# A change to a kernel

A Trainium2 kernel in Tile for eight cores. Each change is traced through the code before it is run; then its result is given, and at the end why.

## The inputs

From the reference program:

~~~python
kernel_name = 'mk_recurrent_d1_jaxref_r2_12dc44'
~~~

The reference program's inputs, by name, type and shape, before any split over the cores:

~~~text
L0_attn_x: bfloat16 [4, 1024, 1024]
L0_attn_qkv_w: bfloat16 [3072, 1024]
L0_attn_qkv_norm_w: bfloat16 [1024]
L0_attn_proj_w: bfloat16 [1024, 1024]
L0_attn_proj_norm_w: bfloat16 [1024]
L0_attn_norm_w: bfloat16 [1024]
L0_attn_s: bfloat16 [16]
L0_ffn_weight: bfloat16 [1024, 1024]
L0_ffn_bias: bfloat16 [1024]
~~~

## The kernel

This version passes the check below. Lines that stand in the diff are not repeated here, as marked.

~~~python
import concourse.bass as bass
from concourse import mybir
from concourse.libnrt import (
    PhysicalAddress,
    get_dma_mask_from_physical,
    logical_to_physical_core_id,
)
from concourse.kernels.custom_comms.operand import DstId, remote_transfer
from concourse.masks import make_identity
F32 = mybir.dt.float32
BF = mybir.dt.bfloat16
U16 = mybir.dt.uint16
ALU = mybir.AluOpType
AF = mybir.ActivationFunctionType
AX = mybir.AxisListType
ET = mybir.EngineType
EPS32 = 1.1920928955078125e-07
NSTEP = 8
def input_shard_spec():
    hg = ("core_b", "hbm")
    return {
        "L0_attn_x": ("core_a", None, None),
        "L0_attn_proj_w": (hg, None),
        "L0_attn_norm_w": (hg,),
        "L0_attn_proj_norm_w": (hg,),
        "L0_attn_s": (hg,),
        "L0_ffn_weight": (hg, None),
        "L0_ffn_bias": (hg,),
    }
def _peers(arm):
    first = arm.logical - arm.logical % 8
    phys = [
        logical_to_physical_core_id(first + r, arm.node_id_4, trn_type="TRN2")
        for r in range(8)
    ]
    return arm.logical % 8, phys
def _split(me, dsts, total):
    per, taken, out = total // len(dsts), 0, []
    for d in dsts:
        free = get_dma_mask_from_physical(me, d) & ~taken
        mine = [e for e in range(16) if free >> e & 1][:per]
        assert len(mine) == per
        m = sum(1 << e for e in mine)
        taken |= m
        out.append(m)
    return out
def kernel(tc, ins, outs):
    with tc.manual_schedule():
        _body(tc, ins, outs)
def _body(tc, ins, outs):
    nc = tc.nc
    x = ins["L0_attn_x"]
    qkv_w = ins["L0_attn_qkv_w"]
    proj_w = ins["L0_attn_proj_w"]
    ffn_w = ins["L0_ffn_weight"]
    out = outs[0]
    V, S, G, T = nc.vector, nc.scalar, nc.gpsimd, nc.tensor
    pools = []
    def pool(**kw):
        p = tc.tile_pool(**kw)
        pools.append(p)
# ... lines 62 to 71 stand in the diff
    psM = pool(name="psM", bufs=2, space=bass.MemoryType.PSUM)
    psS = pool(name="psS", bufs=2, space=bass.MemoryType.PSUM)
# ... lines 74 to 98 stand in the diff
    nc.scalar.dma_start(out=vec[0:8, :], in_=ins["L0_attn_qkv_norm_w"][:].rearrange("(k p) -> k p", p=128))
# ... lines 100 to 105 stand in the diff
    V.memset(onesb[:], 1.0)
    mhalf = sb([128, 4], F32, "mhalf")
    V.memset(mhalf[:], -0.5)
    ident = sb([128, 128], BF, "ident")
    make_identity(nc, ident[:])
    iota_t = sb([128, 128], F32, "iota_t")
    G.iota(iota_t[:], pattern=[[1, 128]], base=0, channel_multiplier=0, allow_small_or_imprecise_dtypes=True)
    diff = sb([128, 128], F32, "diff")
    G.iota(diff[:], pattern=[[1, 128]], base=0, channel_multiplier=-1, allow_small_or_imprecise_dtypes=True)
# ... lines 115 to 137 stand in the diff
            V.bn_stats(out=st[:, i, :], in_=xt[rnd, bb][:, i * 512:(i + 1) * 512])
        mv = small.tile([128, 2], F32, name="mv")
        V.bn_aggr(out=mv[:], in_=st[:])
        a = small.tile([128, 2], F32, name="xa")
        V.tensor_scalar(out=a[:, 0:1], in0=mv[:, 1:2], scalar1=1.0 + EPS32, scalar2=EPS32 * 1e-5, op0=ALU.mult, op1=ALU.add)
        V.tensor_scalar(out=a[:, 1:2], in0=mv[:, 1:2], scalar1=1e-5, scalar2=None, op0=ALU.add)
        ap = small.tile([128, 2], F32, name="xap")
        G.tensor_tensor(out=ap[:], in0=a[:], in1=mhalf[:, 0:2], op=ALU.pow)
        return mv, a, ap
    def ln_apply(rnd, bb, stats):
        mv, a, ap = stats
        h = hpool.tile([128, 1024], BF, name="h")
# ... lines 150 to 160 stand in the diff
        for k in range(8):
# ... lines 162 to 216 stand in the diff
    V.tensor_scalar(out=s_neg[:], in0=cps[:, 0, 0, 0:4], scalar1=-1.0, scalar2=None, op0=ALU.mult)
    sc_neg = sb([128, 2], F32, "sc_neg")
    sv = s_neg[:].rearrange("p (a b) -> p a b", b=2)
    V.tensor_copy(out=sc_neg[0:64, :], in_=sv[0:64, :, 0])
    V.tensor_copy(out=sc_neg[64:128, :], in_=sv[64:128, :, 1])
    lamq = sb([128, 2, 128], BF, "lamq")
    lamT = sb([128, 2], F32, "lamT")
    mask = sb([128, 4, 128], F32, "mask")
    lamr = sb([128, 4], F32, "lamr")
    for h in range(4):
        S.activation(out=mask[:, h, :], in_=diff[:], func=AF.Exp, scale=s_neg[:, h:h + 1])
    for p in range(2):
# ... lines 229 to 286 stand in the diff
        G.memset(t[:], 0.0)
        QB.append(t)
        t = sb([128, 2, 4, 128], BF, "VP%d" % i)
        G.memset(t[:], 0.0)
        VP.append(t)
        t = sb([128, 2, 2, 128], BF, "SB%d" % i)
# ... lines 293 to 359 stand in the diff
        qv = qb[:].rearrange("q p b h t -> q (p b) h t")
        V.tensor_copy(out=qv[0:64, :, 0, :], in_=pv[0:64])
        S.copy(out=qv[64:128, :, 1, :], in_=pv[64:128])
# ... lines 363 to 386 stand in the diff
            for p in range(2):
                T.matmul(ps[:, 2 * p:2 * p + 2, :], lhsT=kt[:, p, bb * 128:(bb + 1) * 128],
                         rhs=qb[:, p, bb, :, :], start=True, stop=True)
            sps.append(ps)
        if not last:
            kps = psT.tile([128, 8, 128], BF, name="psT")
            for bb in range(2):
                for p in range(2):
                    T.transpose(kps[:, bb * 2 + p, :], kt[:, p, bb * 128:(bb + 1) * 128], ident[:])
        st["pr"] = []
        for bb in range(2):
            pm = work.tile([128, 4, 128], BF, name="pm", bufs=3)
            V.tensor_tensor(out=pm[:], in0=sps[bb][:], in1=mask[:], op=ALU.mult)
            st["pr"].append(pm)
        if not last:
            kr = work.tile([128, 2, 4, 64], BF, name="kr")
# ... lines 403 to 419 stand in the diff
        for bb in range(2):
            for p in range(2):
                rhs = bass.AP(vp.tensor, vp[:].offset + bb * 512 + p * 256, [vp[:].ap[0], [192, 2], [1, 64]])
                T.matmul(kvp[:, bb, p, :], lhsT=kr[:, bb, 2 * p:2 * p + 2, :].rearrange("q h d -> q (h d)"),
                         rhs=rhs, start=True, stop=True)
# ... lines 425 to 437 stand in the diff
            sl = slice(64 * hh, 64 * hh + 64)
            kvs = kvp[sl, :, :, 64 * hh:64 * hh + 64]
            if c == 0:
                V.tensor_copy(out=s_new[sl], in_=kvs)
            else:
                V.tensor_tensor(out=s_new[sl], in0=kvs, in1=st["dec"][sl], op=ALU.add)
    def kv_post(c):
        s_new, sb_new = S32[c % 2], SB[c % 2]
        for hh in range(2):
            sl = slice(64 * hh, 64 * hh + 64)
            G.tensor_copy(out=sb_new[sl, :, :, 64 * hh:64 * hh + 64], in_=s_new[sl])
        dec = small.tile([128, 2, 2, 64], F32, name="dec", bufs=2)
        G.tensor_tensor(out=dec[:], in0=s_new[:], in1=lamT[:].unsqueeze(1).unsqueeze(3).to_broadcast([128, 2, 2, 64]),
                        op=ALU.mult)
        st["dec"] = dec
    def stats_mm(c):
        sq = st["sq"]
        sps = psS.tile([128, 2, 2], F32, name="sc")
        for bb in range(2):
            for p in range(2):
                T.matmul(sps[:, bb, :], lhsT=sq[:, p, bb, :], rhs=stw[:, p, :], start=p == 0, stop=p == 1)
        spf = sps[:].rearrange("q b s -> q (b s)")
        ysend = st["ysend"]
# ... lines 461 to 477 stand in the diff
        fs = small.tile([128, 2], F32, name="fs")
        for bb in range(2):
            V.tensor_scalar(out=fs[:, bb:bb + 1], in0=hT[c][bb][:, 1024:1025], scalar1=1.0, scalar2=None, op0=ALU.mult)
            V.scalar_tensor_tensor(out=fs[:, bb:bb + 1], in0=hT[c][bb][:, 1025:1026], scalar=fs[:, bb:bb + 1],
                                   in1=meff[:, 1:2], op0=ALU.add, op1=ALU.mult)
        zf = work.tile([128, 2, 256], F32, name="zf")
# ... lines 484 to 601 stand in the diff
~~~

## The check

Each version is built for the chip and then run in the instruction-level simulator with its race detector on. The run must end, and the outputs must be finite and agree with the reference within bounds. A version can fail by a data race, a semaphore race, a deadlock, NaN or inf, wrong values, a read of memory that it has not written, or a refusal by the build. The simulator fills memory that was never written with NaN and refuses most reads of bytes that still belong to an earlier tile. Tile gives a tile its slot at its first write; tiles of one tag take their slots in the order in which the code first writes them, while other ready work may be reordered; a deadlock over slots is found when the kernel is built.

## Change 1, to the kernel above

~~~diff
--- before.py
+++ after.py
@@ -62,10 +62,11 @@
         return p.__enter__()
     const = pool(name="const", bufs=1)
     wpool = pool(name="wpool", bufs=1)
-    xin = pool(name="xin", bufs=4)
+    xin = pool(name="xin", bufs=1)
     hpool = pool(name="hpool", bufs=2)
     small = pool(name="small", bufs=4)
     zpool = pool(name="zpool", bufs=2)
+    wkeep = pool(name="wkeep", bufs=1)
     wtmp_cm = tc.tile_pool(name="wtmp", bufs=1)
     wtmp = wtmp_cm.__enter__()
     psT = pool(name="psT", bufs=2, space=bass.MemoryType.PSUM)
@@ -74,25 +75,9 @@
     psO = pool(name="psO", bufs=1, space=bass.MemoryType.PSUM)
     def sb(shape, dt=F32, name=None):
         return const.tile(shape, dt, name=name)
-    hg = nc.sync.partition_id() % 4
-    xt = {}
-    def load_x(rnd, bb):
-        t = xin.tile([128, 1024], BF, name="xt")
-        nc.sync.dma_start(out=t[:], in_=x[bb, bass.ds(hg * 128 + rnd * 512, 128), :])
-        xt[rnd, bb] = t
-    wn = [wtmp.tile([128, 2, 1024], BF, name="wn%d" % j) for j in range(5)]
-    def load_qkv(j):
-        nc.sync.dma_start(out=wn[j][:],
-                          in_=qkv_w[bass.ds(hg * 256 + j * 1024, 256), :].rearrange("(a p) d -> p a d", p=128))
-    load_x(0, 0)
-    load_qkv(0)
-    load_qkv(1)
-    load_qkv(2)
-    load_x(0, 1)
-    nc.sync.dma_start(out=wn[3][:], in_=ffn_w[:, :].rearrange("(a p) d -> p a d", p=128))
-    nc.sync.dma_start(out=wn[4][:], in_=proj_w[:, :].rearrange("(a p) d -> p a d", p=128))
-    load_x(1, 0)
-    load_x(1, 1)
+    wn = [(wtmp if j < 3 else wkeep).tile([128, 2, 1024], BF, name="wn%d" % j) for j in range(5)]
+    ffn_v = ffn_w[:, :].rearrange("(a p) d -> p a d", p=128)
+    nc.scalar.dma_start(out=wn[3][:, 0, :], in_=ffn_v[:, 0, :])
     s_row = sb([1, 4], BF, "s_row")
     nc.scalar.dma_start(out=s_row[:], in_=ins["L0_attn_s"][:].unsqueeze(0))
     vec = sb([12, 128], BF, "vec")
@@ -100,6 +85,24 @@
     nc.scalar.dma_start(out=vec[8:10, :], in_=ins["L0_attn_norm_w"][:].rearrange("(k p) -> k p", p=128))
     nc.scalar.dma_start(out=vec[10:12, :], in_=ins["L0_attn_proj_norm_w"][:].rearrange("(k p) -> k p", p=128))
     bias_bc = sb([128, 256], BF, "bias_bc")
+    hg = nc.sync.partition_id() % 4
+    xt = {}
+    def load_x(rnd, bb):
+        t = xin.tile([128, 1024], BF, name="xt%d" % bb)
+        nc.sync.dma_start(out=t[:], in_=x[bb, bass.ds(hg * 128 + rnd * 512, 128), :])
+        xt[rnd, bb] = t
+    def load_qkv(j):
+        nc.sync.dma_start(out=wn[j][:],
+                          in_=qkv_w[bass.ds(hg * 256 + j * 1024, 256), :].rearrange("(a p) d -> p a d", p=128))
+    load_x(0, 0)
+    nc.sync.dma_start(out=wn[3][:, 1, :], in_=ffn_v[:, 1, :])
+    load_qkv(0)
+    load_qkv(1)
+    load_x(0, 1)
+    load_qkv(2)
+    nc.sync.dma_start(out=bias_bc[:], in_=ins["L0_ffn_bias"][:].partition_broadcast(128))
+    bg_v = nc.vector.partition_id() // 4
+    bg_s = nc.scalar.partition_id() // 4
     ones = sb([128, 128], F32, "ones")
     V.memset(ones[:], 1.0)
     onesb = sb([128, 128], BF, "onesb")
@@ -115,23 +118,54 @@
     rev = sb([128, 1], F32, "rev")
     G.iota(rev[:], pattern=[[1, 1]], base=128, channel_multiplier=-1, allow_small_or_imprecise_dtypes=True)
     V.tensor_scalar(out=diff[:], in0=diff[:], scalar1=0.0, scalar2=None, op0=ALU.max)
-    mallA = sb([1, 8, 2], F32, "mallA")
-    mallB = sb([1, 8, 2], F32, "mallB")
+    mall = [sb([1, 8, 2], F32, "mall%d" % i) for i in range(3)]
     hT = [[wpool.tile([128, 1028], BF, name="hT%d_%d" % (c, bb)) for bb in range(2)] for c in range(NSTEP)]
-    yall = [sb([128, 4, 520], BF, "yall%d" % c) for c in range(NSTEP)]
+    LAST = NSTEP - 1
+    yall = [sb([128, 4, 520], BF, "yall%d" % c) for c in range(LAST)]
+    yl = [sb([128, 4, 264], BF, "yl%d" % bb) for bb in range(2)]
     dpool = pool(name="dpool", bufs=1, space=bass.MemoryType.DRAM)
-    obuf = [sb([128, 8, 2, 256], BF, "obuf%d" % c) if c >= NSTEP - 2 else dpool.tile([4, 128, 1024], BF, name="obuf%d" % c)
-            for c in range(NSTEP)]
+    obuf = [dpool.tile([4, 128, 1024], BF, name="obuf%d" % c) for c in range(LAST)]
+    ol = [sb([128, 8, 256], BF, "ol%d" % bb) for bb in range(2)]
     groups = [list(range(8))]
+    nsem = [3, 2 * NSTEP, NSTEP + 1, NSTEP + 1, 3 + 4 + 2 * (NSTEP + 1)]
     col = tc.collective(
-        replica_groups=groups, sems=2 + 4 * NSTEP,
-        shared_outs=[mallA[:], mallB[:]] + [t[:] for h in hT for t in h] + [t[:] for t in yall] + [t[:] for t in obuf])
+        replica_groups=groups, sems=sum(nsem),
+        shared_outs=[t[:] for t in mall] + [t[:] for h in hT for t in h] + [t[:] for t in yall + yl + obuf + ol])
     cc = col.__enter__()
-    sems = list(cc.sems)
-    sem_a, sem_b = sems[0:2]
-    sem_h = [sems[2 + 2 * c:4 + 2 * c] for c in range(NSTEP)]
-    sem_y = sems[2 + 2 * NSTEP:2 + 3 * NSTEP]
-    sem_o = sems[2 + 3 * NSTEP:]
+    free_sems = list(cc.sems)
+    def take(n):
+        r = free_sems[:n]
+        del free_sems[:n]
+        return r
+    sem_m = take(3)
+    sem_h = [take(2) for c in range(NSTEP)]
+    sem_y = take(NSTEP + 1)
+    sem_o = take(NSTEP + 1)
+    unsettled = {}
+    def sent(key, slot, n, src):
+        unsettled[key] = (slot, n, src)
+    def settle(key):
+        if key in unsettled:
+            slot, n, src = unsettled.pop(key)
+            cc.wait_inc(slot, n, acquire_for_writing=[src], block_collective=True)
+    def mean_send(i, src):
+        (slot,) = take(1)
+        inc = cc.remote_dma_broadcast_einops(mall[i][:], src, remote_sem=sem_m[i], repeat="R p f -> S p R f", local_sem=slot)
+        sent(("m", i), slot, nc.gpsimd.remote_dma_broadcast_local_sem_inc, src)
+        cc.wait_inc(sem_m[i], inc, acquire=[mall[i][:]])
+    def group_send(key, src, dst_of, sem_of):
+        (slot,) = take(1)
+        for arm in tc.SwitchCoreId([ET.Pool], n=256):
+            r, phys = _peers(arm)
+            me, g0 = phys[r], r - r % 4
+            dsts = phys[g0:g0 + 4]
+            tr = []
+            for d, m in zip(dsts, _split(me, dsts, 16)):
+                pa = PhysicalAddress.from_phys(d)
+                tr.append(remote_transfer(dst_ids=[DstId(rid=pa.rid, pnc=pa.pnc)], dma_engine_mask=m,
+                                          remote_sem=sem_of(r % 4).sem, src=src, dst=dst_of(r % 4)))
+            cc.remote_dma_fused(tr, local_sem=slot)
+        sent(key, slot, 16, src)
     def ln_stats(rnd, bb):
         st = small.tile([128, 2, 6], F32, name="st")
         for i in range(2):
@@ -150,11 +184,11 @@
         V.tensor_scalar(out=h[:], in0=xt[rnd, bb][:], scalar1=mv[:, 0:1], scalar2=ap[:, 0:1],
                         op0=ALU.subtract, op1=ALU.mult)
         hs = hpool.tile([128, 1028], BF, name="hsend")
-        ic = small.tile([128, 1], F32, name="xic")
-        V.tensor_scalar(out=ic[:], in0=ap[:, 1:2], scalar1=a[:, 0:1], scalar2=ap[:, 0:1], op0=ALU.mult, op1=ALU.mult)
-        V.tensor_copy(out=hs[:, 1024:1025], in_=ic[:])
-        V.tensor_tensor(out=hs[:, 1025:1026], in0=ic[:], in1=hs[:, 1024:1025], op=ALU.subtract)
-        G.memset(hs[:, 1026:1028], 0.0)
+        ic = small.tile([128, 2], F32, name="xic")
+        V.tensor_scalar(out=ic[:, 0:1], in0=ap[:, 1:2], scalar1=a[:, 0:1], scalar2=ap[:, 0:1], op0=ALU.mult, op1=ALU.mult)
+        V.tensor_copy(out=hs[:, 1024:1025], in_=ic[:, 0:1])
+        V.tensor_tensor(out=hs[:, 1025:1026], in0=ic[:, 0:1], in1=hs[:, 1024:1025], op=ALU.subtract)
+        V.memset(hs[:, 1026:1028], 0.0)
         return h, hs
     def h_transpose(h):
         ps = psT.tile([128, 8, 128], BF, name="psT")
@@ -162,55 +196,59 @@
             T.transpose(ps[:, k, :], h[:, k * 128:(k + 1) * 128], ident[:])
         return ps
     def send_h(rnd, bb, hs):
-        for arm in tc.SwitchCoreId([ET.Pool], n=256):
-            r, phys = _peers(arm)
-            me, g0 = phys[r], r - r % 4
-            dsts = phys[g0:g0 + 4]
-            c = r % 4 + 4 * rnd
-            tr = []
-            for d, m in zip(dsts, _split(me, dsts, 16)):
-                pa = PhysicalAddress.from_phys(d)
-                tr.append(remote_transfer(dst_ids=[DstId(rid=pa.rid, pnc=pa.pnc)], dma_engine_mask=m,
-                                          remote_sem=sem_h[c][bb].sem, src=hs[:], dst=hT[c][bb][:]))
-            cc.remote_dma_fused(tr)
+        group_send(("h", rnd, bb), hs[:], lambda g: hT[g + 4 * rnd][bb][:], lambda g: sem_h[g + 4 * rnd][bb])
         for g in range(4):
             cc.wait_inc(sem_h[g + 4 * rnd][bb], 4, acquire=[hT[g + 4 * rnd][bb][:]])
-    wT = [wpool.tile([128, 8, 256], BF, name="wT%d" % j) for j in range(5)]
+    wq = wpool.tile([128, 8, 256], BF, name="wq")
+    wkv = wpool.tile([128, 8, 512], BF, name="wkv")
+    wf = wpool.tile([128, 8, 256], BF, name="wf")
+    wp = wpool.tile([128, 8, 256], BF, name="wp")
+    wT = [wq[:], wkv[:, :, 0:256], wkv[:, :, 256:512], wf[:], wp[:]]
     wabs = {}
     def w_and(j):
-        t = wtmp.tile([128, 2048], BF, name="wabs", bufs=2)
-        V.tensor_scalar(out=t[:].bitcast(U16), in0=wn[j][:].rearrange("p a d -> p (a d)").bitcast(U16),
+        t = wkeep.tile([128, 1024], BF, name="wabs", bufs=2)
+        V.tensor_scalar(out=t[:].bitcast(U16), in0=wn[j][:, bass.ds(bg_v, 1), :].rearrange("p a d -> p (a d)").bitcast(U16),
                         scalar1=0x7FFF, scalar2=None, op0=ALU.bitwise_and)
         wabs[j] = t
     def w_sum(j, dst, first, last):
-        for i in range(16):
+        for i in range(8):
             T.matmul(dst, lhsT=wabs[j][:, i * 128:(i + 1) * 128], rhs=onesb[:, 0:1],
-                     start=first and i == 0, stop=last and i == 15)
+                     start=first and i == 0, stop=last and i == 7)
     def w_tr(j, a):
         ps = psT.tile([128, 8, 128], BF, name="psT")
         for k in range(8):
             T.transpose(ps[:, k, :], wn[j][:, a, k * 128:(k + 1) * 128], ident[:])
         return ps
     def w_ev(j, a, ps, eng):
+        dst = wT[j][:, :, a * 128:(a + 1) * 128]
         if eng is S:
-            S.copy(out=wT[j][:, :, a * 128:(a + 1) * 128], in_=ps[:])
+            S.copy(out=dst, in_=ps[:])
         else:
-            V.tensor_copy(out=wT[j][:, :, a * 128:(a + 1) * 128], in_=ps[:])
-    def w_q1(j, inv, eng):
-        z = zpool.tile([128, 8, 256], BF, name="z")
-        if eng is S:
-            S.activation(out=z[:], in_=wT[j][:], func=AF.Copy, scale=inv, bias=192.0)
-        else:
-            V.tensor_scalar(out=z[:], in0=wT[j][:], scalar1=inv, scalar2=192.0, op0=ALU.mult, op1=ALU.add)
-        return z
-    def w_q2(j, z, nw):
-        V.tensor_scalar(out=z[:], in0=z[:], scalar1=-192.0, scalar2=-1.0, op0=ALU.add, op1=ALU.max)
-        if nw is None:
-            V.tensor_scalar(out=wT[j][:], in0=z[:], scalar1=1.0, scalar2=None, op0=ALU.min)
-        else:
-            for k in range(8):
-                V.tensor_scalar(out=wT[j][:, k, :], in0=z[:, k, :], scalar1=1.0, scalar2=nw[:, k:k + 1],
-                                op0=ALU.min, op1=ALU.mult)
+            V.tensor_copy(out=dst, in_=ps[:])
+    def z_act(z, w, inv):
+        S.activation(out=z, in_=w, func=AF.Copy, scale=inv, bias=192.0)
+    def z_dve(z, w, inv):
+        V.tensor_scalar(out=z, in0=w, scalar1=inv, scalar2=192.0, op0=ALU.mult, op1=ALU.add)
+    def z_low(z):
+        V.tensor_scalar(out=z, in0=z, scalar1=-192.0, scalar2=-1.0, op0=ALU.add, op1=ALU.max)
+    def z_high(w, z):
+        V.tensor_scalar(out=w, in0=z, scalar1=1.0, scalar2=None, op0=ALU.min)
+    def z_high_nw(w, z, nw):
+        for k in range(8):
+            V.tensor_scalar(out=w[:, k, :], in0=z[:, k, :], scalar1=1.0, scalar2=nw[:, k:k + 1], op0=ALU.min, op1=ALU.mult)
+    def new_z():
+        return zpool.tile([128, 8, 512], BF, name="z")
+    def mean_in2(i):
+        ps = psS.tile([128, 16], F32, name="sc")
+        T.matmul(ps[:], lhsT=ones[0:1, :], rhs=mall[i][:].rearrange("p r f -> p (r f)"), start=True, stop=True)
+        tot = sb([128, 2], F32, "tot%d" % i)
+        V.tensor_reduce(out=tot[:], in_=ps[:].rearrange("p (r f) -> p f r", f=2), axis=AX.X, op=ALU.add)
+        return tot
+    def mean_in(i, lo):
+        T.matmul(pacc[:, lo:lo + 16], lhsT=ones[0:1, :], rhs=mall[i][:].rearrange("p r f -> p (r f)"), start=True, stop=True)
+        tot = sb([128, 2], F32, "tot%d" % i)
+        V.tensor_reduce(out=tot[:], in_=pacc[:, lo:lo + 16].rearrange("p (r f) -> p f r", f=2), axis=AX.X, op=ALU.add)
+        return tot
     cps = psO.tile([128, 2, 2, 128], F32, name="ops")
     T.matmul(cps[:, 0, 0, 0:4], lhsT=onesb[0:1, :], rhs=s_row[:], start=True, stop=True)
     s_neg = sb([128, 4], F32, "s_neg")
@@ -229,58 +267,77 @@
         S.activation(out=lamq[:, p, :], in_=iota_t[:], func=AF.Exp, scale=sc_neg[:, p:p + 1])
     S.activation(out=lamT[:], in_=sc_neg[:], func=AF.Exp, scale=128.0)
     S.activation(out=lamr[:], in_=s_neg[:], func=AF.Exp, scale=rev[:, 0:1])
+    pacc = psO.tile([128, 512], F32, name="kvps")
+    meff = sb([128, 3], F32, "meff")
+    minv = sb([128, 3], F32, "minv")
+    msend = [sb([1, 2], F32, "msend%d" % i) for i in range(3)]
+    part = sb([128, 4], F32, "part")
+    for t in msend:
+        V.memset(t[:], 0.0)
+    f0 = w_tr(3, 0)
+    w_ev(3, 0, f0, V)
     st00 = ln_stats(0, 0)
-    w_and(0)
-    pacc = psO.tile([128, 512], F32, name="kvps")
-    q0 = w_tr(0, 0)
-    q1 = w_tr(0, 1)
-    w_sum(0, pacc[:, 0:1], True, False)
-    w_ev(0, 0, q0, V)
+    f1 = w_tr(3, 1)
+    w_ev(3, 1, f1, S)
+    w_and(3)
+    w_sum(3, pacc[:, 1:2], True, True)
     h00, hs00 = ln_apply(0, 0, st00)
+    V.tensor_copy(out=part[:, 1:2], in_=pacc[:, 1:2])
     hp = h_transpose(h00)
-    w_ev(0, 1, q1, V)
+    T.matmul(cps[0:1, 0, 1, 1:2], lhsT=part[:, 1:2], rhs=ones[:, 0:1], start=True, stop=True)
+    V.tensor_copy(out=msend[1][:, 0:1], in_=cps[0:1, 0, 1, 1:2])
+    mean_send(1, msend[1][:])
     V.tensor_copy(out=hs00[:, 0:1024], in_=hp[:].rearrange("p k t -> p (k t)"))
     send_h(0, 0, hs00)
-    G.affine_select(out=mask[:], in_=mask[:], pattern=[[0, 4], [1, 128]], compare_op=ALU.is_ge,
-                    fill=0.0, base=0, channel_multiplier=-1)
-    wsumK = sb([128, 1], F32, "wsumK")
-    wjunk = zpool.tile([128, 8, 256], BF, name="z")
-    S.activation(out=wjunk[:].rearrange("p k f -> p (k f)"), in_=wn[1][:].rearrange("p a d -> p (a d)"), func=AF.Abs,
-                 accum_out=wsumK[:])
-    k0 = w_tr(1, 0)
-    w_ev(1, 0, k0, S)
-    w_and(2)
-    w_sum(2, pacc[:, 0:1], False, True)
-    part = sb([128, 2], F32, "part")
-    V.tensor_copy(out=part[:, 0:1], in_=pacc[:, 0:1])
-    T.matmul(cps[0:1, 0, 1, 0:1], lhsT=part[:, 0:1], rhs=ones[:, 0:1], start=True, stop=False)
-    T.matmul(cps[0:1, 0, 1, 0:1], lhsT=wsumK[:], rhs=ones[:, 0:1], start=False, stop=True)
-    msA = sb([1, 2], F32, "msA")
-    V.memset(msA[:], 0.0)
-    V.tensor_copy(out=msA[:, 0:1], in_=cps[0:1, 0, 1, 0:1])
-    inc = cc.remote_dma_broadcast_einops(mallA[:], msA[:], remote_sem=sem_a, repeat="R p f -> S p R f")
-    cc.wait_inc(sem_a, inc, acquire=[mallA[:]])
+    wsumQ = sb([128, 1], F32, "wsumQ")
+    wjunk = zpool.tile([128, 8, 512], BF, name="z")
+    S.activation(out=wjunk[:, 0:2, :].rearrange("p k f -> p (k f)"),
+                 in_=wn[0][:, bass.ds(bg_s, 1), :].rearrange("p a d -> p (a d)"), func=AF.Abs, accum_out=wsumQ[:])
+    q0 = w_tr(0, 0)
+    w_ev(0, 0, q0, S)
+    w_and(1)
+    w_sum(1, pacc[:, 0:1], True, False)
     vps = psS.tile([128, 12], BF, name="sc")
     T.transpose(vps[:], vec[:], ident[0:12, 0:12])
     vcol = sb([128, 12], F32, "vcol")
     V.tensor_copy(out=vcol[:], in_=vps[:])
     nwq32, nwo32 = vcol[:, 0:8], vcol[:, 8:10]
-    stw = sb([128, 2, 2], BF, "stw")
-    V.memset(stw[:], 1.0)
-    V.tensor_tensor(out=stw[:, :, 1], in0=nwo32, in1=nwo32, op=ALU.mult)
-    nwy = sb([128, 2], F32, "nwy")
-    V.tensor_tensor(out=nwy[:], in0=nwo32, in1=vcol[:, 10:12], op=ALU.mult)
     st01 = ln_stats(0, 1)
-    k1 = w_tr(1, 1)
-    w_ev(1, 1, k1, S)
-    v0 = w_tr(2, 0)
-    w_ev(2, 0, v0, V)
-    v1 = w_tr(2, 1)
-    w_ev(2, 1, v1, S)
+    totF = mean_in(1, 32)
+    V.tensor_scalar(out=meff[:, 1:2], in0=totF[:, 0:1], scalar1=1.0 / (1024 * 1024), scalar2=None, op0=ALU.mult)
+    V.tensor_scalar(out=minv[:, 1:2], in0=meff[:, 1:2], scalar1=1e-10, scalar2=None, op0=ALU.add)
+    V.reciprocal(out=minv[:, 1:2], in_=minv[:, 1:2])
+    z = new_z()
+    zf_ = z[:, :, 0:256]
+    z_dve(zf_, wf[:], minv[:, 1:2])
+    z_low(zf_)
+    z_high(wf[:], zf_)
+    w_and(2)
+    w_sum(2, pacc[:, 0:1], False, True)
     h01, hs01 = ln_apply(0, 1, st01)
     hp = h_transpose(h01)
+    V.tensor_copy(out=part[:, 0:1], in_=pacc[:, 0:1])
+    T.matmul(cps[0:1, 0, 1, 0:1], lhsT=part[:, 0:1], rhs=ones[:, 0:1], start=True, stop=False)
+    T.matmul(cps[0:1, 0, 1, 0:1], lhsT=wsumQ[:], rhs=ones[:, 0:1], start=False, stop=True)
+    V.tensor_copy(out=msend[0][:, 0:1], in_=cps[0:1, 0, 1, 0:1])
+    mean_send(0, msend[0][:])
     V.tensor_copy(out=hs01[:, 0:1024], in_=hp[:].rearrange("p k t -> p (k t)"))
     send_h(0, 1, hs01)
+    q1 = w_tr(0, 1)
+    w_ev(0, 1, q1, S)
+    for j in (1, 2):
+        for a in range(2):
+            ps = w_tr(j, a)
+            w_ev(j, a, ps, S)
+    load_x(1, 1)
+    nc.sync.dma_start(out=wn[4][:], in_=proj_w[:, :].rearrange("(a p) d -> p a d", p=128))
+    load_x(1, 0)
+    xs = wpool.tile([128, 2, NSTEP, 256], BF, name="xs")
+    for bb in range(2):
+        nc.sync.dma_start(out=xs[:, bb, :, :],
+                          in_=x[bb].rearrange("(c p) d -> p c d", p=128)[:, :, bass.ds(hg * 256, 256)])
+    G.affine_select(out=mask[:], in_=mask[:], pattern=[[0, 4], [1, 128]], compare_op=ALU.is_ge,
+                    fill=0.0, base=0, channel_multiplier=-1)
     QB, VP, SB = [], [], []
     for i in range(2):
         t = sb([128, 2, 2, 2, 128], BF, "QB%d" % i)
@@ -293,67 +350,22 @@
         G.memset(t[:], 0.0)
         SB.append(t)
     S32 = [sb([128, 2, 2, 64], F32, "S32_%d" % i) for i in range(2)]
-    f0 = w_tr(3, 0)
-    w_ev(3, 0, f0, S)
-    f1 = w_tr(3, 1)
-    w_ev(3, 1, f1, S)
-    meff = sb([128, 3], F32, "meff")
-    minv = sb([128, 3], F32, "minv")
-    T.matmul(pacc[:, 16:32], lhsT=ones[0:1, :], rhs=mallA[:].rearrange("p r f -> p (r f)"), start=True, stop=True)
-    totA = sb([128, 2], F32, "totA")
-    V.tensor_reduce(out=totA[:], in_=pacc[:, 16:32].rearrange("p (r f) -> p f r", f=2), axis=AX.X, op=ALU.add)
-    V.tensor_scalar(out=meff[:, 0:1], in0=totA[:, 0:1], scalar1=0.5 / (3072 * 1024), scalar2=1e-5, op0=ALU.mult, op1=ALU.max)
-    V.reciprocal(out=minv[:, 0:1], in_=meff[:, 0:1])
-    z = w_q1(0, minv[:, 0:1], V)
-    zk = w_q1(1, minv[:, 0:1], S)
-    w_q2(0, z, nwq32)
-    zv = w_q1(2, minv[:, 0:1], S)
-    w_q2(1, zk, nwq32)
-    nc.scalar.dma_start(out=bias_bc[:], in_=ins["L0_ffn_bias"][:].partition_broadcast(128))
-    xs = wpool.tile([128, 2, NSTEP, 256], BF, name="xs")
-    for bb in range(2):
-        nc.sync.dma_start(out=xs[:, bb, :, :],
-                          in_=x[bb].rearrange("(c p) d -> p c d", p=128)[:, :, bass.ds(hg * 256, 256)])
+    stw = sb([128, 2, 2], BF, "stw")
+    G.memset(stw[:], 1.0)
+    G.tensor_tensor(out=stw[:, :, 1], in0=nwo32, in1=nwo32, op=ALU.mult)
+    nwy = sb([128, 2], F32, "nwy")
+    G.tensor_tensor(out=nwy[:], in0=nwo32, in1=vcol[:, 10:12], op=ALU.mult)
     cst = sb([128, 4], F32, "cst")
-    def startup_fp():
-        w_and(3)
-        w_sum(3, pacc[:, 1:2], True, True)
-        w_and(4)
-        w_sum(4, pacc[:, 2:3], True, True)
-        partB = sb([128, 2], F32, "partB")
-        V.tensor_copy(out=partB[:], in_=pacc[:, 1:3])
-        T.matmul(cps[0:1, 0, 1, 4:6], lhsT=ones[:, 0:1], rhs=partB[:], start=True, stop=True)
-        msB = sb([1, 2], F32, "msB")
-        V.tensor_copy(out=msB[:], in_=cps[0:1, 0, 1, 4:6])
-        inc = cc.remote_dma_broadcast_einops(mallB[:], msB[:], remote_sem=sem_b, repeat="R p f -> S p R f")
-        cc.wait_inc(sem_b, inc, acquire=[mallB[:]])
-    def startup_fp2():
-        T.matmul(pacc[:, 32:48], lhsT=ones[0:1, :], rhs=mallB[:].rearrange("p r f -> p (r f)"), start=True, stop=True)
-        tot = sb([128, 2], F32, "totB")
-        V.tensor_reduce(out=tot[:], in_=pacc[:, 32:48].rearrange("p (r f) -> p f r", f=2), axis=AX.X, op=ALU.add)
-        V.tensor_scalar(out=meff[:, 1:2], in0=tot[:, 0:1], scalar1=0.5 / (1024 * 1024), scalar2=None, op0=ALU.mult)
-        V.tensor_scalar(out=meff[:, 2:3], in0=tot[:, 1:2], scalar1=0.5 / (1024 * 1024), scalar2=1e-5, op0=ALU.mult, op1=ALU.max)
-        md = sb([128, 2], F32, "md")
-        V.tensor_scalar(out=md[:, 0:1], in0=meff[:, 1:2], scalar1=1e-10, scalar2=None, op0=ALU.add)
-        V.tensor_copy(out=md[:, 1:2], in_=meff[:, 2:3])
-        V.reciprocal(out=minv[:, 1:3], in_=md[:])
-    def startup_cst():
-        m3 = sb([128, 1], F32, "m3")
-        V.tensor_scalar(out=m3[:], in0=meff[:, 0:1], scalar1=meff[:, 0:1], scalar2=meff[:, 0:1], op0=ALU.mult, op1=ALU.mult)
-        V.tensor_scalar(out=cst[:, 0:1], in0=m3[:], scalar1=m3[:, 0:1], scalar2=1.0 / (64 * 1024), op0=ALU.mult, op1=ALU.mult)
-        V.tensor_scalar(out=cst[:, 1:2], in0=m3[:], scalar1=meff[:, 2:3], scalar2=0.125, op0=ALU.mult, op1=ALU.mult)
-        V.tensor_scalar(out=cst[:, 2:3], in0=cst[:, 0:1], scalar1=EPS32, scalar2=None, op0=ALU.mult)
     st = {}
     def htv(c, bb, k):
         return hT[c][bb][:, k * 128:(k + 1) * 128]
-    def qk_mm(c, j):
-        ps = psM.tile([128, 2, 256], F32, name="mm")
+    def new_mm():
+        return psM.tile([128, 2, 256], F32, name="mm")
+    def qk_mm(c, j, ps, bb):
         for p in range(2):
-            for bb in range(2):
-                for k in range(8):
-                    T.matmul(ps[:, p, bb * 128:(bb + 1) * 128], lhsT=wT[j][:, k, p * 128:(p + 1) * 128],
-                             rhs=htv(c, bb, k), start=k == 0, stop=k == 7)
-        return ps
+            for k in range(8):
+                T.matmul(ps[:, p, bb * 128:(bb + 1) * 128], lhsT=wT[j][:, k, p * 128:(p + 1) * 128],
+                         rhs=htv(c, bb, k), start=k == 0, stop=k == 7)
     def q_ev(c, ps):
         qb = QB[c % 2]
         pv = ps[:].rearrange("q p (b t) -> q (p b) t", b=2)
@@ -363,24 +375,21 @@
         ql = work.tile([128, 2, 2, 128], BF, name="ql")
         V.tensor_tensor(out=ql[:], in0=ps[:].rearrange("q p (b t) -> q p b t", b=2),
                         in1=lamq[:].unsqueeze(2).to_broadcast([128, 2, 2, 128]), op=ALU.mult)
-        st["ql"] = ql
+        st["ql", c] = ql
     def k_ev(c, ps):
         kt = work.tile([128, 2, 256], BF, name="kt")
         S.copy(out=kt[:], in_=ps[:])
-        st["kt"] = kt
-    def tok_mm(c, j):
-        ps = psM.tile([128, 2, 256], F32, name="mm")
-        for bb in range(2):
-            for k in range(8):
-                T.matmul(ps[:, bb, :], lhsT=htv(c, bb, k), rhs=wT[j][:, k, :], start=k == 0, stop=k == 7)
-        return ps
+        st["kt", c] = kt
+    def tok_mm(c, j, ps, bb):
+        for k in range(8):
+            T.matmul(ps[:, bb, :], lhsT=htv(c, bb, k), rhs=wT[j][:, k, :], start=k == 0, stop=k == 7)
     def v_ev(c, ps):
         vp = VP[c % 2]
         vv = bass.AP(vp.tensor, vp[:].offset, [vp[:].ap[0], [256, 4], [192, 2], [1, 64]])
         S.copy(out=vv, in_=ps[:].rearrange("q b (p h e) -> q (b p) h e", p=2, h=2))
     def scores(c):
         last = c == NSTEP - 1
-        qb, kt = QB[c % 2], st["kt"]
+        qb, kt = QB[c % 2], st["kt", c]
         sps = []
         for bb in range(2):
             ps = psS.tile([128, 4, 128], F32, name="sc")
@@ -403,17 +412,18 @@
             V.tensor_tensor(out=kr[:], in0=kps[:, 0:4, :].rearrange("q (b p) (h d) -> q b (p h) d", b=2, h=2),
                             in1=lamr[:].unsqueeze(1).unsqueeze(3).to_broadcast([128, 2, 4, 64]), op=ALU.mult)
             st["kr"] = kr
-    def ops_mm(c):
-        pr, vp, ql, sbd = st["pr"], VP[c % 2], st["ql"], SB[(c + 1) % 2]
-        ops = psO.tile([128, 2, 2, 128], F32, name="ops")
-        for p in range(2):
-            for bb in range(2):
+    def ops_mm(c, bbs=(0, 1)):
+        pr, vp, ql, sbd = st["pr"], VP[c % 2], st["ql", c], SB[(c + 1) % 2]
+        if 0 in bbs:
+            st["ops"] = psO.tile([128, 2, 2, 128], F32, name="ops")
+        ops = st["ops"]
+        for bb in bbs:
+            for p in range(2):
                 for h in range(2):
                     T.matmul(ops[:, p, bb, :], lhsT=vp[:, bb, 2 * p + h, :], rhs=pr[bb][:, 2 * p + h, :],
                              start=h == 0, stop=(h == 1 and c == 0))
                 if c > 0:
                     T.matmul(ops[:, p, bb, :], lhsT=sbd[:, bb, p, :], rhs=ql[:, p, bb, :], start=False, stop=True)
-        st["ops"] = ops
     def kv_mm(c):
         vp, kr = VP[c % 2], st["kr"]
         kvp = psO.tile([128, 2, 2, 128], F32, name="kvps")
@@ -425,13 +435,32 @@
         st["kvp"] = kvp
     def y_scale(c):
         ops = st["ops"]
-        ysend = work.tile([128, 520], BF, name="ysend", bufs=3)
+        ysend = work.tile([128, 520], BF, name="ysend", bufs=4)
         sq = work.tile([128, 2, 2, 128], BF, name="sq")
         S.activation(out=sq[:], in_=ops[:], func=AF.Square)
         for p in range(2):
             V.tensor_scalar(out=ysend[:, p * 256:(p + 1) * 256], in0=ops[:, p, :, :].rearrange("q b t -> q (b t)"),
                             scalar1=nwy[:, p:p + 1], scalar2=None, op0=ALU.mult)
         st["ysend"], st["sq"] = ysend, sq
+    def y_scale_last(bb):
+        ops = st["ops"]
+        ysend = work.tile([128, 264], BF, name="ysl", bufs=2)
+        sq = work.tile([128, 2, 128], BF, name="sql", bufs=2)
+        S.activation(out=sq[:], in_=ops[:, :, bb, :], func=AF.Square)
+        for p in range(2):
+            V.tensor_scalar(out=ysend[:, p * 128:(p + 1) * 128], in0=ops[:, p, bb, :],
+                            scalar1=nwy[:, p:p + 1], scalar2=None, op0=ALU.mult)
+        return ysend, sq
+    def stats_last(bb, ysend, sq):
+        sps = psS.tile([128, 2], F32, name="sc")
+        for p in range(2):
+            T.matmul(sps[:], lhsT=sq[:, p, :], rhs=stw[:, p, :], start=p == 0, stop=p == 1)
+        V.tensor_copy(out=ysend[:, 256:258], in_=sps[:])
+        V.tensor_tensor(out=ysend[:, 258:260], in0=sps[:], in1=ysend[:, 256:258], op=ALU.subtract)
+        V.memset(ysend[:, 260:264], 0.0)
+        i = LAST + bb
+        group_send(("y", i), ysend[:], lambda g: yl[bb][:, g, :], lambda g: sem_y[i])
+        cc.wait_inc(sem_y[i], 16, acquire=[yl[bb][:]])
     def kv_add(c):
         s_new, kvp = S32[c % 2], st["kvp"]
         for hh in range(2):
@@ -461,17 +490,8 @@
         V.tensor_copy(out=ysend[:, 512:516], in_=spf)
         V.tensor_tensor(out=ysend[:, 516:520], in0=spf, in1=ysend[:, 512:516], op=ALU.subtract)
     def send_y(c):
-        ysend = st["ysend"]
-        for arm in tc.SwitchCoreId([ET.Pool], n=256):
-            r, phys = _peers(arm)
-            me, g0 = phys[r], r - r % 4
-            dsts = phys[g0:g0 + 4]
-            tr = []
-            for d, m in zip(dsts, _split(me, dsts, 16)):
-                pa = PhysicalAddress.from_phys(d)
-                tr.append(remote_transfer(dst_ids=[DstId(rid=pa.rid, pnc=pa.pnc)], dma_engine_mask=m,
-                                          remote_sem=sem_y[c].sem, src=ysend[:], dst=yall[c][:, r % 4, :]))
-            cc.remote_dma_fused(tr)
+        settle(("y", c - 2))
+        group_send(("y", c), st["ysend"][:], lambda g: yall[c][:, g, :], lambda g: sem_y[c])
         cc.wait_inc(sem_y[c], 16, acquire=[yall[c][:]])
     gs = {}
     def ffn_ev(c, ps):
@@ -484,118 +504,213 @@
         for bb in range(2):
             V.scalar_tensor_tensor(out=zf[:, bb, :], in0=ps[:, bb, :], scalar=fs[:, bb:bb + 1], in1=bias_bc[:],
                                    op0=ALU.mult, op1=ALU.add)
-        g = work.tile([128, 2, 256], BF, name="g", bufs=3)
+        g = work.tile([128, 2, 256], BF, name="g", bufs=6)
         S.activation(out=g[:], in_=zf[:], func=AF.Silu)
         gs[c] = g
-    def rr_chain(c):
-        ya = yall[c]
-        ss = small.tile([128, 4], F32, name="ss")
-        V.tensor_reduce(out=ss[:], in_=ya[:, :, 512:520].rearrange("q g (l f) -> q f g l", l=2), axis=AX.XY, op=ALU.add)
+    def rr_chain(c, ya, lo, nb):
+        ss = small.tile([128, 2 * nb], F32, name="ss%d" % nb)
+        V.tensor_reduce(out=ss[:], in_=ya[:, :, lo:lo + 4 * nb].rearrange("q g (l f) -> q f g l", l=2), axis=AX.XY, op=ALU.add)
         sv_ = ss[:].rearrange("q (b s) -> q b s", s=2)
-        r1 = small.tile([128, 2], F32, name="r1")
+        r1 = small.tile([128, nb], F32, name="r1%d" % nb)
         V.tensor_scalar(out=r1[:], in0=sv_[:, :, 0], scalar1=cst[:, 2:3], scalar2=1e-6 * EPS32, op0=ALU.mult, op1=ALU.add)
-        r2 = small.tile([128, 2], F32, name="r2")
+        r2 = small.tile([128, nb], F32, name="r2%d" % nb)
         V.scalar_tensor_tensor(out=r2[:], in0=sv_[:, :, 1], scalar=cst[:, 0:1], in1=r1[:], op0=ALU.mult, op1=ALU.add)
-        G.tensor_tensor(out=r2[:], in0=r2[:], in1=mhalf[:, 0:2], op=ALU.pow)
-        rr = small.tile([128, 2], F32, name="rr")
-        G.tensor_tensor(out=rr[:], in0=r2[:], in1=cst[:, 1:2].to_broadcast([128, 2]), op=ALU.mult)
-        st["rr"] = rr
+        G.tensor_tensor(out=r2[:], in0=r2[:], in1=mhalf[:, 0:nb], op=ALU.pow)
+        rr = small.tile([128, nb], F32, name="rr%d" % nb)
+        G.tensor_tensor(out=rr[:], in0=r2[:], in1=cst[:, 1:2].to_broadcast([128, nb]), op=ALU.mult)
+        return rr
     def proj_mm(c, bb, ps):
         ya = yall[c]
         for j in range(8):
             o = (j % 2) * 256 + bb * 128
             T.matmul(ps[:, bb, :], lhsT=ya[:, j // 2, o:o + 128], rhs=wT[4][:, j, :], start=j == 0, stop=j == 7)
-    def proj_ev(c, ps):
-        rr, g = st["rr"], gs[c]
+    def proj_ev(c, ps, rr):
+        g = gs[c]
         tmp = work.tile([128, 2, 256], BF, name="tmp")
         for bb in range(2):
             V.scalar_tensor_tensor(out=tmp[:, bb, :], in0=ps[:, bb, :], scalar=rr[:, bb:bb + 1], in1=g[:, bb, :],
                                    op0=ALU.mult, op1=ALU.mult)
-        ob = work.tile([128, 2, 256], BF, name="ob", bufs=3)
+        ob = work.tile([128, 2, 256], BF, name="ob", bufs=4)
         V.tensor_tensor(out=ob[:], in0=tmp[:], in1=xs[:, :, c, :], op=ALU.add)
         return ob
     def send_o(c, ob):
-        staged = c >= NSTEP - 2
+        settle(("o", c - 2))
+        (slot,) = take(1)
         for arm in tc.SwitchCoreId([ET.Pool, ET.SP], n=256):
             r, phys = _peers(arm)
             pa = PhysicalAddress.from_phys(phys[0])
             (m,) = _split(phys[r], [phys[0]], 8)
-            if staged:
-                src, dst = ob[:].rearrange("p b f -> p (b f)"), obuf[c][:, r, :, :].rearrange("p b f -> p (b f)")
-            else:
-                g0 = (r % 4) * 256
-                src, dst = ob[:], obuf[c][2 * (r // 4):2 * (r // 4) + 2, :, g0:g0 + 256].rearrange("b p f -> p b f")
+            g0 = (r % 4) * 256
             cc.remote_dma_fused([remote_transfer(
-                dst_ids=[DstId(rid=pa.rid, pnc=pa.pnc)], dma_engine_mask=m, remote_sem=sem_o[c].sem, src=src, dst=dst)])
+                dst_ids=[DstId(rid=pa.rid, pnc=pa.pnc)], dma_engine_mask=m, remote_sem=sem_o[c].sem, src=ob[:],
+                dst=obuf[c][2 * (r // 4):2 * (r // 4) + 2, :, g0:g0 + 256].rearrange("b p f -> p b f"))], local_sem=slot)
             if r == 0:
                 cc.wait_inc(sem_o[c], 64, acquire=[obuf[c][:]])
-                if not staged:
-                    nc.sync.dma_start(out=out[:, c * 128:(c + 1) * 128, :], in_=obuf[c][:])
-                    continue
+                nc.sync.dma_start(out=out[:, c * 128:(c + 1) * 128, :], in_=obuf[c][:])
+        sent(("o", c), slot, 8, ob[:])
+    def out_last(bb):
+        c = LAST
+        rr = rr_chain(c, yl[bb], 256, 1)
+        ps = new_mm()
+        for j in range(8):
+            o = (j % 2) * 128
+            T.matmul(ps[:, 0, :], lhsT=yl[bb][:, j // 2, o:o + 128], rhs=wT[4][:, j, :], start=j == 0, stop=j == 7)
+        tmp = work.tile([128, 256], BF, name="tmpl")
+        V.scalar_tensor_tensor(out=tmp[:], in0=ps[:, 0, :], scalar=rr[:, 0:1], in1=gs[c][:, bb, :], op0=ALU.mult, op1=ALU.mult)
+        ob = work.tile([128, 256], BF, name="obl")
+        V.tensor_tensor(out=ob[:], in0=tmp[:], in1=xs[:, bb, c, :], op=ALU.add)
+        (slot,) = take(1)
+        i = LAST + bb
+        for arm in tc.SwitchCoreId([ET.Pool, ET.SP], n=256):
+            r, phys = _peers(arm)
+            pa = PhysicalAddress.from_phys(phys[0])
+            (m,) = _split(phys[r], [phys[0]], 8)
+            cc.remote_dma_fused([remote_transfer(
+                dst_ids=[DstId(rid=pa.rid, pnc=pa.pnc)], dma_engine_mask=m, remote_sem=sem_o[i].sem, src=ob[:],
+                dst=ol[bb][:, r, :])], local_sem=slot)
+            if r == 0:
+                cc.wait_inc(sem_o[i], 64, acquire=[ol[bb][:]])
                 for bg in range(2):
-                    for bb in range(2):
-                        nc.sync.dma_start(
-                            out=out[2 * bg + bb, c * 128:(c + 1) * 128, :].rearrange("p (h f) -> p h f", h=4),
-                            in_=obuf[c][:, 4 * bg:4 * bg + 4, bb, :])
-    work = None
-    p0 = w_tr(4, 0)
-    p1 = w_tr(4, 1)
-    w_ev(4, 0, p0, S)
-    w_ev(4, 1, p1, S)
-    startup_fp()
-    w_q2(2, zv, nwq32)
+                    nc.sync.dma_start(
+                        out=out[2 * bg + bb, c * 128:(c + 1) * 128, :].rearrange("p (h f) -> p h f", h=4),
+                        in_=ol[bb][:, 4 * bg:4 * bg + 4, :])
+        sent(("o", i), slot, 8, ob[:])
+    def proj_sum():
+        p0 = w_tr(4, 0)
+        p1 = w_tr(4, 1)
+        w_ev(4, 0, p0, S)
+        w_ev(4, 1, p1, S)
+        w_and(4)
+        w_sum(4, pacc[:, 2:3], True, True)
+        V.tensor_copy(out=part[:, 2:3], in_=pacc[:, 2:3])
+        T.matmul(cps[0:1, 0, 1, 2:3], lhsT=part[:, 2:3], rhs=ones[:, 0:1], start=True, stop=True)
+        V.tensor_copy(out=msend[2][:, 0:1], in_=cps[0:1, 0, 1, 2:3])
+        mean_send(2, msend[2][:])
+    def proj_quant():
+        tot = mean_in2(2)
+        V.tensor_scalar(out=meff[:, 2:3], in0=tot[:, 0:1], scalar1=1.0 / (1024 * 1024), scalar2=1e-5, op0=ALU.mult, op1=ALU.max)
+        V.reciprocal(out=minv[:, 2:3], in_=meff[:, 2:3])
+        zp = new_z()
+        z_act(zp[:, :, 0:256], wp[:], minv[:, 2:3])
+        z_low(zp[:, :, 0:256])
+        z_high(wp[:], zp[:, :, 0:256])
+        m3 = sb([128, 1], F32, "m3")
+        V.tensor_scalar(out=m3[:], in0=meff[:, 0:1], scalar1=meff[:, 0:1], scalar2=meff[:, 0:1], op0=ALU.mult, op1=ALU.mult)
+        V.tensor_scalar(out=cst[:, 0:1], in0=m3[:], scalar1=m3[:, 0:1], scalar2=1.0 / (64 * 1024), op0=ALU.mult, op1=ALU.mult)
+        V.tensor_scalar(out=cst[:, 1:2], in0=m3[:], scalar1=meff[:, 2:3], scalar2=0.125, op0=ALU.mult, op1=ALU.mult)
+        V.tensor_scalar(out=cst[:, 2:3], in0=cst[:, 0:1], scalar1=EPS32, scalar2=None, op0=ALU.mult)
+    early = 4
+    psf = {}
+    for c in range(early):
+        psf[c] = new_mm() if c < 2 else psS.tile([128, 2, 256], F32, name="sc")
+        tok_mm(c, 3, psf[c], 0)
+    for c in range(early):
+        tok_mm(c, 3, psf[c], 1)
+    totA = mean_in(0, 16)
+    V.tensor_scalar(out=meff[:, 0:1], in0=totA[:, 0:1], scalar1=1.0 / (3072 * 1024), scalar2=1e-5, op0=ALU.mult, op1=ALU.max)
+    V.reciprocal(out=minv[:, 0:1], in_=meff[:, 0:1])
+    z = new_z()
+    z_dve(z[:, :, 0:256], wq[:], minv[:, 0:1])
+    zkv = new_z()
+    z_act(zkv[:, :, 0:256], wT[1], minv[:, 0:1])
+    z_act(zkv[:, :, 256:512], wT[2], minv[:, 0:1])
+    z_low(z[:, :, 0:256])
+    z_high_nw(wq[:], z[:, :, 0:256], nwq32)
     wtmp_cm.__exit__(None, None, None)
     work = pool(name="work", bufs=2, reuse_waits="tile")
+    ffn_ev(0, psf[0])
+    z_low(zkv[:])
+    z_high_nw(wkv[:], zkv[:], nwq32)
+    ffn_ev(1, psf[1])
+    ps = new_mm()
+    qk_mm(0, 0, ps, 0)
+    qk_mm(0, 0, ps, 1)
     for c in range(NSTEP):
-        psq = qk_mm(c, 0)
-        q_ev(c, psq)
-        psk = qk_mm(c, 1)
-        k_ev(c, psk)
-        psv = tok_mm(c, 2)
-        v_ev(c, psv)
+        last = c == LAST
+        if c == 0:
+            q_ev(0, ps)
+        ps = new_mm()
+        qk_mm(c, 1, ps, 0)
+        qk_mm(c, 1, ps, 1)
+        k_ev(c, ps)
+        ps = new_mm()
+        tok_mm(c, 2, ps, 0)
+        tok_mm(c, 2, ps, 1)
+        v_ev(c, ps)
+        if c == 0:
+            ffn_ev(2, psf[2])
+            ffn_ev(3, psf[3])
         scores(c)
         if c == 0:
-            startup_fp2()
-            zf_ = w_q1(3, minv[:, 1:2], S)
-            w_q2(3, zf_, None)
-            zp_ = w_q1(4, minv[:, 2:3], S)
-            w_q2(4, zp_, None)
-            startup_cst()
-        psf = tok_mm(c, 3)
-        ffn_ev(c, psf)
-        if c in (1, 2):
-            stx = ln_stats(1, c - 1)
+            proj_sum()
+        if c == 0:
+            psq = new_mm()
+            qk_mm(1, 0, psq, 0)
+            qk_mm(1, 0, psq, 1)
+        elif last:
+            rr = rr_chain(c - 1, yall[c - 1], 512, 2)
+            psp = new_mm()
+            proj_mm(c - 1, 0, psp)
+            proj_mm(c - 1, 1, psp)
+        elif c < early:
+            rr = rr_chain(c - 1, yall[c - 1], 512, 2)
+            psp = new_mm()
+            proj_mm(c - 1, 0, psp)
+            proj_mm(c - 1, 1, psp)
+        else:
+            psf[c] = new_mm()
+            tok_mm(c, 3, psf[c], 0)
+            tok_mm(c, 3, psf[c], 1)
+            ffn_ev(c, psf[c])
+            rr = rr_chain(c - 1, yall[c - 1], 512, 2)
+        if last:
+            ops_mm(c, (0,))
+            y0 = y_scale_last(0)
+            ops_mm(c, (1,))
+            y1 = y_scale_last(1)
+            ob = proj_ev(c - 1, psp, rr)
+            psf[c] = new_mm()
+            tok_mm(c, 3, psf[c], 0)
+            stats_last(0, *y0)
+            stats_last(1, *y1)
+            send_o(c - 1, ob)
+            tok_mm(c, 3, psf[c], 1)
+            ffn_ev(c, psf[c])
+            out_last(0)
+            out_last(1)
+            break
+        ops_mm(c)
+        kv_mm(c)
+        y_scale(c)
+        kv_add(c)
         if c > 0:
-            rr_chain(c - 1)
-        ops_mm(c)
-        if c < NSTEP - 1:
-            kv_mm(c)
-        y_scale(c)
-        if c < NSTEP - 1:
-            kv_add(c)
-        if c > 0:
-            psp = psM.tile([128, 2, 256], F32, name="mm")
-            proj_mm(c - 1, 0, psp)
+            psq = new_mm()
+            qk_mm(c + 1, 0, psq, 0)
         stats_mm(c)
         send_y(c)
         if c > 0:
+            qk_mm(c + 1, 0, psq, 1)
+        if c >= early:
+            psp = new_mm()
+            proj_mm(c - 1, 0, psp)
             proj_mm(c - 1, 1, psp)
-            ob = proj_ev(c - 1, psp)
-        if c < NSTEP - 1:
-            kv_post(c)
+        kv_post(c)
+        if c > 0:
+            ob = proj_ev(c - 1, psp, rr)
+        q_ev(c + 1, psq)
         if c > 0:
             send_o(c - 1, ob)
+        if c == 0:
+            proj_quant()
         if c in (1, 2):
-            h, hs = ln_apply(1, c - 1, stx)
+            h, hs = ln_apply(1, 2 - c, stx)
             hp = h_transpose(h)
             S.copy(out=hs[:, 0:1024], in_=hp[:].rearrange("p k t -> p (k t)"))
-            send_h(1, c - 1, hs)
-    c = NSTEP - 1
-    rr_chain(c)
-    psp = psM.tile([128, 2, 256], F32, name="mm")
-    proj_mm(c, 0, psp)
-    proj_mm(c, 1, psp)
-    send_o(c, proj_ev(c, psp))
+            send_h(1, 2 - c, hs)
+        if c in (0, 1):
+            stx = ln_stats(1, 1 - c)
+    for key in list(unsettled):
+        settle(key)
     col.__exit__(None, None, None)
     for p in reversed(pools):
         p.__exit__(None, None, None)
~~~

### Trace

1. The hunks, in order.
 - Pools: `xin` goes to bufs=1 with tags `xt0`/`xt1`; new `wkeep` holds `wn3`, `wn4`, `wabs`.
 - Loads: x, qkv, ffn and bias are reordered; `bg_v`, `bg_s` are added.
 - Collective: three `mall` tiles, `yl`, `ol`, 62 semaphores, `settle`, `mean_send`, `group_send` with `local_sem`.
 - Weights: `wkv` merges K and V; `w_and` takes one half of each shard; `z` grows to 512 columns; `mean_in`, `mean_in2`.
 - Startup: the ffn mean goes first; `pacc` holds sums in columns 0..2 and totals at 16..31 and 32..47.
 - Main loop: ffn for steps 0..3 early, the last step split per `bb`, output sends with settles.

2. x loads. `load_x(1, 1)` writes the one `xt1` slot, and `load_x(1, 0)` the `xt0` slot. The last readers of the old tiles are `ln_apply(0, 1, st01)` and `ln_apply(0, 0, st00)`, both written earlier in the code. First writes follow old reads, so the slots can be released. Round 1 then runs bb=1 first: `ln_stats(1, 1)` at c=0 and `ln_apply(1, 1, stx)` at c=1; `ln_stats(1, 0)` at c=1, applied at c=2. The indices match.

3. Half-shard sums. Does a factor go missing? Cores r and r+4 load the same 256 rows (`hg`), and `bg_v = partition_id() // 4` picks half 0 or 1. Eight cores then cover each weight once, which fits the change from `0.5 / (3072 * 1024)` to `1.0 / (3072 * 1024)`. `wabs` is [128, 1024], so eight 128-column blocks match `range(8)`. Q is summed on ScalarE through `accum_out=wsumQ`, also with the half at `bg_s`. The arithmetic intended is right.

4. Semaphores. `nsem` is 3, 16, 9, 9 and 3+4+18=25, in all 62. Local slots taken: 3 means, 4 h sends, 7+2 y, 7+2 o, in all 25. Nothing runs out. Each receive semaphore has its own index: y 0..6, then 7 and 8 for the last halves; the same for o.

5. PSUM slots of `mm` (2) and `sc` (2). `psf[0]`, `psf[1]` hold both `mm` slots; `ffn_ev(0)` and `ffn_ev(1)` come before the `qk_mm(0, 0)` tile and the K tile need theirs. `psf[2]`, `psf[3]` hold both `sc` slots and are read by `ffn_ev(2)`, `ffn_ev(3)` before `scores(0)`. At c=1: K, V, `psp`, `psq`; `proj_ev` and `q_ev` free the last two before K of c=2. At c=4: `psf`, evicted by `ffn_ev`, then `psq`, then `psp`. At c=7: `psp` is read by `proj_ev` before `psf[7]` is written with the other slot still available. No cycle appears.

6. `pacc` and `cps` have bufs=1 in `psO`. Their last users are in `proj_sum()` at c=0, before `ops_mm(0)` and `kv_mm(0)` first write the next tiles of those tags. `proj_quant` uses `mean_in2` through `psS`, so it does not touch a released `pacc`. `wn[4]` and `wabs` sit in `wkeep`, which stays open after `wtmp` closes. These lifetimes hold.

7. Accumulation in `pacc`. It is [128, 512] fp32, 2 KiB per partition: exactly one bank. TensorE order in startup:
 - `w_sum(3, pacc[:, 1:2], True, True)`: closed, copied to `part[:, 1:2]`.
 - `w_sum(1, pacc[:, 0:1], True, False)`: i=0 starts, i=1..7 accumulate; column 0 holds the K sum and the group stays open.
 - `totF = mean_in(1, 32)`: `T.matmul(pacc[:, lo:lo + 16], ..., start=True, stop=True)`, lhsT `ones[0:1, :]`, so 128 output partitions.
 - `w_sum(2, pacc[:, 0:1], False, True)`: i=0..7, none with start.
Does the middle start disturb column 0? The Trainium skill's PSUM page states that a `first_mm` matmul clears the written bits of the whole 2 KiB bank on every quadrant it writes, without clearing data. With 128 output partitions, all four quadrants are cleared. Column 0's bit is therefore 0 when V's i=0 matmul arrives. It overwrites the K sum and sets the bit; i=1..7 add. Column 0 ends with sum|V| alone.

8. Can the order differ? `kernel` runs under `tc.manual_schedule()`, and the three calls stand in that order in the code. There is also a path through VectorE's written order: `totF` feeds `meff[:, 1:2]`, `minv` and `z_dve`, placed on VectorE before `w_and(2)`, whose `wabs` feeds V's sum. Even without that schedule, a move of the totals matmul outside the open group would have to pass accesses of the same tile. In the version before, `w_sum(0, ..., True, False)` and `w_sum(2, ..., False, True)` had no `pacc` matmul between them; `mean` totals came after, so this hazard is new.

9. Effect. `part[:, 0:1]` takes V only; `wsumQ` adds Q through two adjacent matmuls in `cps` (start then stop, nothing between). `mall[0]` thus carries Q+V, and `meff[:, 0:1]` is divided by the full 3072*1024. For similar thirds it is about 2/3 of the true mean, so `minv` is about 1.5 times too large. The z path rounds w·inv with +192 in bf16 and clips to ±1: the zero threshold falls from 0.5 to about 0.33 of the mean magnitude. For bell-shaped weights, about a tenth of all Q, K and V weights become ±1 instead of 0. The output norm cancels a common scale, but not a changed ternary pattern. Everything remains finite: K's bytes were written, reciprocals are of positive values.

10. Remaining places. `settle(("y", c - 2))` runs before the four-deep `ysend` returns to a slot (y 0 settled in `send_y(2)`, rewritten at c=4); `ob` with four slots is likewise settled. The h sends are settled only at the end, while `hsend` has two slots and round 1 rewrites them at c=1 and c=2. Is the source read finished by then? The y receives of step 0 depend on peers that waited for the h tiles for their early ffn matmuls, `tok_mm(c, 3, ...)` for c=0..3, ahead of sending y. That orders the remote arrival before the c=1 rewrite in practice; whether the detector counts it rests on helper code that is not printed. This is at most a possible fault.

11. Space. `z` adds 8 KiB, `ol` in place of SBUF `obuf` frees 8 KiB, `xin` frees 4 KiB; `wkeep` keeps 12 KiB that `work` used to recover. Several `work` tiles and constants are not counted here, so no total is formed.

12. Weighing. On a chip, by the Trainium skill's PSUM page, the overwritten K sum is certain on every schedule, raises no error on its own, and leads to finite, wrong quantised weights. The h source reuse is merely possible. The forecast is a run to the end with values outside the bounds; the remaining doubt is how loose the bounds are, since the residual `xs` is part of the output.

Verdict before the run: it gives wrong values (chance of passing: 8 in 100).

### Result

The version deadlocked.

~~~text
concourse.bass_interp.DeadlockException: Deadlock detected!
Tile hsend_2387 (needed by I-2390, InstTensorCopy from kernel.py::189) is waiting for a slot of tag 'hsend' (without tag= or offset=, a tile's tag is its name) of pool 'hpool' (bufs=2); all of that tag's slots are held by hsend_295, hsend_636.
If the tiles on a line above must be live at the same time, raise bufs= for their tag or give some of them another tag.
Core 0, ins I-2391, InstTensorTensor from kernel.py::190 deadlocked waiting for instruction I-2390, InstTensorCopy from kernel.py::189 to complete in instruction I-2391
Core 0, ins I-2392, InstMemset from kernel.py::191 deadlocked waiting for instruction I-2391, InstTensorTensor from kernel.py::190 to start in instruction I-2392
Core 0, ins I-2403, BassTileSwitchBlock from kernel.py::158 deadlocked waiting for instruction I-2390, InstTensorCopy from kernel.py::189 to complete in instruction I-2403
Core 0, ins I-2403, BassTileSwitchBlock from kernel.py::158 deadlocked waiting for instruction I-2392, InstMemset from kernel.py::191 to complete in instruction I-2403
Core 0, ins I-2403, BassTileSwitchBlock from kernel.py::158 deadlocked waiting for instruction I-2391, InstTensorTensor from kernel.py::190 to complete in instruction I-2403
Core 0, ins I-2403, BassTileSwitchBlock from kernel.py::158 deadlocked waiting for instruction I-2402, InstTensorCopy from kernel.py::708 to complete in instruction I-2403
Core 0, ins I-2660, InstRemoteWaitInc from kernel.py::201 deadlocked waiting for instruction I-2659, InstRemoteDMAHostgenTriggerAnt from kernel.py::167 to start in instruction I-2660
Core 0, ins I-2660, InstRemoteWaitInc from kernel.py::201 deadlocked waiting for instruction I-2508, InstRemoteDMAHostgenTriggerAnt from kernel.py::167 to start in instruction I-2660
Core 0, ins I-2660, InstRemoteWait
~~~

## Trying a fix

The message says that `hsend_2387`, first written by the `V.tensor_copy` into `hs[:, 1024:1025]`, waits for one of the two `hsend` slots, held by `hsend_295` and `hsend_636`. Those are `hs00` and `hs01`. Change 1 gave their sends a `local_sem`, whose `wait_inc(..., acquire_for_writing=[src])` stands in `settle`. For the h keys only the closing loop calls it, after round 1 has to write its tiles, so neither slot can be released. The later lines follow from this; the last is cut. `send_y` and `send_o` settle key `c - 2` in time. A repair can settle ("h", 0, 0) before the c=1 `ln_apply` and ("h", 0, 1) before that of c=2. Step 7's overwritten K sum is a separate fault: `mean_in2(1)` moves those totals out of the open group's bank.

~~~diff
--- before.py
+++ after.py
@@ -304,5 +304,5 @@
     nwq32, nwo32 = vcol[:, 0:8], vcol[:, 8:10]
     st01 = ln_stats(0, 1)
-    totF = mean_in(1, 32)
+    totF = mean_in2(1)
     V.tensor_scalar(out=meff[:, 1:2], in0=totF[:, 0:1], scalar1=1.0 / (1024 * 1024), scalar2=None, op0=ALU.mult)
     V.tensor_scalar(out=minv[:, 1:2], in0=meff[:, 1:2], scalar1=1e-10, scalar2=None, op0=ALU.add)
@@ -704,4 +704,5 @@
             proj_quant()
         if c in (1, 2):
+            settle(("h", 0, c - 1))
             h, hs = ln_apply(1, 2 - c, stx)
             hp = h_transpose(h)
~~~

Each settle now precedes the first write that needs its slot, and waits only for a send issued long before, so no cycle between cores arises. The ffn totals take an `sc` slot of `psS`, free again before `psf[2]` and `psf[3]`, and the K and V sums share an undisturbed group. The semaphore count stays 62. A second slot cycle or a race that the deadlock hid remains possible. Chance of passing: 82 in 100.

The patched version passed the check.

The run confirms that the two settles end the deadlock and that the values agree within the bounds; the patched version was not run on a chip. The patch cures the slot fault and keeps the change. In return, Pool waits for the round-0 sends at c=1 and c=2, which holds this collective's later sends. The `mean_in2(1)` hunk was not run alone, so the effect of step 7's fault is not proven.

## Why change 1 failed

A slot comes free only after every access to its tile, and a `settle` with `acquire_for_writing=[src]` is such an access wherever the code places it. The message gives the slot half of this rule, the printed `settle` the other half. Before the change `send_h` called `cc.remote_dma_fused(tr)` with no local slot, so no late access held `hsend`.

The second rule has no part in the deadlock and is for PSUM: no other starting matmul may fall inside an open accumulation group of its bank and quadrants. Before the change, no `pacc` matmul with a start stood between `w_sum(0, ..., True, False)` and `w_sum(2, ..., False, True)`.

On a chip. The build stops while the instructions are being ordered, so no program exists and nothing reaches a chip.

The trace in hindsight. Step 10 saw that the h sends are settled only at the end and that `hsend` has two slots, then asked only whether the source read would be finished in time. It assumed that a slot is reused once the data has left, and called the matter "at most a possible fault". The printed `settle` takes `src`, so the tile stays live until that line. Counting first writes (two in round 0, a third at c=1) against zero h settles before c=1 shows the ring.

Step 12 therefore ranked the faults wrongly, and its forecast of a run to the end was false: a deadlock found at the build precedes any value.

Step 7's fault stands by the code and the Trainium skill's PSUM page. The patched version does not have it: the ffn totals go to a `psS` tile there, so no start in `pacc` falls inside the open group. Step 9's size estimate was not run.

To carry over. When a change makes a send's source reusable only after an explicit settle, count for each tag the first writes against `bufs`, and check that the settle of the oldest tile stands before the write that needs its slot.
